# A change to a kernel

A Trainium2 kernel in raw Bass. Each change is traced through the code before it is run; then its result is given, and at the end why.

## The inputs

The reference program's inputs, by name, type and shape:

~~~text
r_numerical_input: float32 [1024, 13]
r_categorical_inputs: int32 [1024, 26]
L0_rec_emb_tables: float32 [26, 12500, 128]
L0_rec_bw0: float32 [512, 13]
L0_rec_bb0: float32 [512]
L0_rec_bw1: float32 [256, 512]
L0_rec_bb1: float32 [256]
L0_rec_bw2: float32 [128, 256]
L0_rec_bb2: float32 [128]
L0_rec_tw0: float32 [1024, 480]
L0_rec_tb0: float32 [1024]
L0_rec_tw1: float32 [1024, 1024]
L0_rec_tb1: float32 [1024]
L0_rec_tw2: float32 [512, 1024]
L0_rec_tb2: float32 [512]
L0_rec_tw3: float32 [256, 512]
L0_rec_tb3: float32 [256]
L0_rec_tw4: float32 [1, 256]
L0_rec_tb4: float32 [1]
~~~

## The kernel

This version passes the check below.

~~~python
from contextlib import ExitStack
import concourse.bass as bass
import concourse.mybir as mybir
F32 = mybir.dt.float32
F32R = mybir.dt.float32r
I32 = mybir.dt.int32
ALU = mybir.AluOpType
ACT = mybir.ActivationFunctionType
P = 128
B = 1024
TILES = B // P
GROUPS = TILES // 2
N = 2 * P
DENSE = 13
TABLES = 26
D = 128
BOT = (512, 256, 128)
TOP = (1024, 1024, 512, 256)
PAIRS = TABLES * (TABLES + 1) // 2
TOP_IN = D + PAIRS + 1
HALF = TABLES // 2
TURNS = (4, 3, 3, 3)
TURN0 = tuple(sum(TURNS[:q]) for q in range(4))
NT = 2 * len(TURNS)
SLOT = 32
QUAD = 4
QROWS = P // QUAD
SPANS = 4
SPAN = QROWS // SPANS
PER_BANK = 4
SMALL = 14
SMALL_HALF = SMALL // 2
def big_column(c, r):
    return 18 - r + 4 * c
def small_place():
    place = []
    for c in range(3):
        for r in range(4):
            j, at = 11 + r - 4 * c, 32 * r + big_column(c, r)
            place.append((j, c, at))
            if c == 2 and r < 2:
                place.append((2 - r, c, at + j))
    return place
SMALL_PLACE = small_place()
KCH = (4, 8, 8, 4)
STAGE = 1024
STAGES = 3
W_OFF = [sum(KCH[m] * TOP[m] for m in range(n)) for n in range(4)]
W_COLS = W_OFF[3] + KCH[3] * TOP[3]
LOADS = W_COLS // STAGE
BOT_BLOCKS = [(n, m) for n in range(3) for m in range(BOT[n] // P)]
TOP_BLOCKS = [(n, m) for n in range(4) for m in range(TOP[n] // P)]
HID = len(TOP_BLOCKS) - TOP[3] // P
NB = len(TOP_BLOCKS) + 1
BOT_PARTS = GROUPS
BOT_N = B // BOT_PARTS
BOT_NB = len(BOT_BLOCKS) * BOT_PARTS
PART0 = [0, 8, 16]
VECS = (4, 2, 1, 8, 8, 4, 2, 2)
V_BOT = (0, 4, 6)
V_TOP = (7, 15, 23, 27)
V_LAST = 29
def tile_units(d):
    return [("turn", d, c) for c in range(NT)] + [("dots", d, s) for s in range(SPANS)]
LEAD = 6
PACE = 26
def group_order(units):
    order = []
    units = list(units)
    now = due = 0
    for i, (n, _) in enumerate(TOP_BLOCKS):
        order.append(("block", i))
        now += 3 * KCH[n]
        if i == HID - 1:
            order.append(("split",))
        while units and now >= due:
            unit = units.pop(0)
            order.append(unit)
            if unit[0] == "turn":
                now += TURNS[unit[2] % 4]
                due += PACE
                if unit[2] == NT - 1:
                    due = now + 1
            else:
                now += 2 * SPAN
                due = now + 1 if unit[2] == 1 else now
    return order + units + [("last",)]
PAIR_UNITS = tile_units(0) + tile_units(1)
ORDER = group_order(PAIR_UNITS[LEAD:] + [("turn", 2, c) for c in range(LEAD)])
NEXT_LAST_ORDER = group_order(PAIR_UNITS[LEAD:])
LAST_ORDER = [("block", i) for i in range(len(TOP_BLOCKS))] + [("last",)]
def start_order():
    units = tile_units(0) + tile_units(1) + [("turn", 2, c) for c in range(LEAD)]
    blocks = [4, 1, 1, 1, 4, 1, 1, 1] + [0] * SPANS + [0, 0, 4, 1, 1, 1, 0, 0] + [0] * SPANS + [4, 1, 1, 1] + [0] * (LEAD - 4)
    order, b = [], 0
    for n, unit in enumerate(units):
        for _ in range(blocks[n]):
            order.append(("bottom", *divmod(b, len(BOT_BLOCKS))))
            b += 1
        order.append(unit)
        if n < LOADS:
            order.append(("weights", n))
    return order + [("split",)]
START_ORDER = start_order()
def build(nc, xT, idx, tables, bw0, bw1, bw2, w0, w1, w2, w3, vecs, last_bias, out):
    with ExitStack() as ctx:
        def sb(name, shape, dt, stack=ctx):
            return stack.enter_context(nc.sbuf_tensor(name, shape, dt))
        def sem(name):
            return ctx.enter_context(nc.semaphore(name))
        w_hi = sb("w_hi", [P, W_COLS], F32R)
        w_lo = sb("w_lo", [P, W_COLS], F32R)
        bottom = sb("bottom", [P, B], F32)
        ident = sb("ident", [P, P], F32)
        vec = sb("vec", [P, sum(VECS)], F32)
        bias4 = sb("bias4", [P, 1], F32)
        rows_of = sb("rows_of", [P, TILES * TABLES], I32)
        rows_now = sb("rows_now", [P, 2, TABLES], I32)
        gathered = sb("gathered", [P, HALF, D], F32)
        vT = sb("vT", [P, QROWS, QUAD, SLOT], F32)
        pairs = sb("pairs", [P, 3, 2, P], F32)
        relu = sb("relu", [P, 2, N], F32)
        y = sb("y", [P, TILES], F32)
        dots_j = sb("dots_j", [32 + SMALL_HALF, SMALL_HALF, P], F32)
        with ExitStack() as first:
            idx_raw = sb("idx_raw", [P, TILES * TABLES], I32, first)
            idx_wrap = sb("idx_wrap", [P, TILES * TABLES], I32, first)
            x_in = sb("x_in", [DENSE, B], F32, first)
            bw0_sb = sb("bw0_sb", [DENSE, BOT[0]], F32, first)
            bw1_sb = sb("bw1_sb", [P, BOT[0] // P, BOT[1]], F32, first)
            bw2_sb = sb("bw2_sb", [P, BOT[1] // P, BOT[2]], F32, first)
            hb0 = sb("hb0", [P, BOT[0] // P, BOT_N], F32, first)
            hb1 = sb("hb1", [P, BOT[1] // P, BOT_N], F32, first)
            stage = sb("stage", [P, STAGES, STAGE], F32, first)
        h_a = sb("h_a", [P, 8, 2, N], F32R)
        h_b = sb("h_b", [P, 8, 2, N], F32R)
        acc = ctx.enter_context(nc.psum_tensor("acc", [P, 2, 512], F32))
        turned = ctx.enter_context(nc.psum_tensor("turned", [P, 2, 512], F32))
        dots = ctx.enter_context(nc.psum_tensor("dots", [P, 2, 2, 512], F32))
        small_in = sem("small_in")
        idx_in = sem("idx_in")
        stage_in = [sem(f"stage_in{s}") for s in range(STAGES)]
        w_hi_done = sem("w_hi_done")
        w_lo_done = sem("w_lo_done")
        ident_zero = sem("ident_zero")
        ident_done = sem("ident_done")
        base_done = sem("base_done")
        idx_steps = sem("idx_steps")
        rows_copied = sem("rows_copied")
        rows_in = [sem(f"rows_in{q}") for q in range(len(TURNS))]
        part_free = sem("part_free")
        turn_done = sem("turn_done")
        vT_act = sem("vT_act")
        vT_dve = sem("vT_dve")
        vT_pads = sem("vT_pads")
        vT_bottom = sem("vT_bottom")
        span_done = sem("span_done")
        span_act = sem("span_act")
        span_dve = sem("span_dve")
        pairs_zero = sem("pairs_zero")
        pairs_in = sem("pairs_in")
        x_hi_done = sem("x_hi_done")
        x_lo_done = sem("x_lo_done")
        block_done = sem("block_done")
        block_read = sem("block_read")
        part_done = sem("part_done")
        y_out = sem("y_out")
        def w_part(w, n, k, m):
            at = W_OFF[n] + k * TOP[n] + m * P
            return w[:, at:at + P]
        def rows_of_group(g):
            return bass.ds(g * N, N)
        def layer_in(n):
            return (h_b, h_a, h_b, h_a)[n]
        def out_of(n):
            return (h_a, h_b, h_a)[n]
        block = ctx.enter_context(nc.Block())
        @block.sync
        def _(sp):
            sp.dma_start(idx_raw[:], idx).then_inc(idx_in, 16)
            sp.dma_start(x_in[:], xT).then_inc(small_in, 16)
            sp.dma_start(bw0_sb[:], bw0).then_inc(small_in, 16)
            sp.dma_start(vec[:], vecs).then_inc(small_in, 16)
            sp.dma_start(bw1_sb[:], bw1.rearrange("(k p) o -> p k o", p=P)).then_inc(small_in, 16)
            sp.dma_start(bw2_sb[:], bw2.rearrange("(k p) o -> p k o", p=P)).then_inc(small_in, 16)
            sp.dma_start(bias4[:], last_bias.to_broadcast([P, 1])).then_inc(small_in, 16)
            def load_weights(n):
                s = n % STAGES
                if n >= STAGES:
                    sp.wait_ge(w_lo_done, n - STAGES + 1)
                layer = max(m for m in range(4) if W_OFF[m] <= n * STAGE)
                src = (w0, w1, w2, w3)[layer]
                chunks = STAGE // TOP[layer]
                k = (n * STAGE - W_OFF[layer]) // TOP[layer]
                sp.dma_start(stage[:, s, :].rearrange("p (k o) -> p k o", k=chunks),
                             src[k * P:(k + chunks) * P, :].rearrange("(k p) o -> p k o", p=P)
                             ).then_inc(stage_in[s], 16)
            def move_pairs(t, d):
                sp.wait_ge(span_act, SPANS * (t + 1))
                sp.wait_ge(span_dve, SPANS * (t + 1))
                for j, c, at in SMALL_PLACE:
                    lower = j <= SMALL_HALF
                    sp.dma_start(pairs[at:at + j, c, d, :],
                                 dots_j[32 * lower:32 * lower + j, (j - 1) % SMALL_HALF, :]
                                 ).then_inc(pairs_in, 16)
            for n in range(LOADS - 1):
                load_weights(n)
            move_pairs(0, 0)
            load_weights(LOADS - 1)
            move_pairs(1, 1)
            with sp.Fori(1, GROUPS) as g:
                for d in range(2):
                    move_pairs(2 * g + d, d)
            sp.wait_ge(block_read, BOT_NB + NB * GROUPS)
            sp.dma_start(out.rearrange("(p t) o -> p (t o)", p=P), y[:]).then_inc(y_out, 16)
            sp.wait_ge(y_out, 16)
        @block.gpsimd
        def _(pool):
            nc.gpsimd.iota(rows_of[:], [[0, TILES], [tables.shape[0] // TABLES, TABLES]],
                           base=0, channel_multiplier=0).then_inc(base_done, 1)
            nc.gpsimd.memset(ident[:], 0.0).then_inc(ident_zero, 1)
            pool.wait_ge(ident_zero, 1)
            nc.gpsimd.affine_select(out=ident[:], in_=ident[:], compare_op=ALU.not_equal, fill=1.0, base=0,
                                    pattern=[[-1, P]], channel_multiplier=1).then_inc(ident_done, 1)
            def take_rows(t, d):
                nc.gpsimd.tensor_copy(rows_now[:, d, :], rows_of[:, bass.ds(t * TABLES, TABLES)]
                                      ).then_inc(rows_copied, 1)
            def gather(t, d, half, first_use=False):
                for q, n in enumerate(TURNS):
                    if not first_use:
                        pool.wait_ge(turn_done, NT * t + 4 * half + q - 3)
                        pool.sem_inc(part_free, 1)
                    for e in range(TURN0[q], TURN0[q] + n):
                        c = HALF * half + e
                        nc.gpsimd.indirect_dma_start(
                            gathered[:, e, :], None, tables,
                            bass.IndirectOffsetOnAxis(ap=rows_now[:, d, c:c + 1], axis=0)
                        ).then_inc(rows_in[q], 16)
            pool.wait_ge(idx_steps, 4)
            take_rows(0, 0)
            take_rows(1, 1)
            pool.wait_ge(rows_copied, 2)
            gather(0, 0, 0, first_use=True)
            gather(0, 0, 1)
            for half in range(2):
                gather(1, 1, half)
            with pool.Fori(1, TILES // 2) as k:
                for q, n in enumerate(TURNS):
                    pool.wait_ge(rows_in[q], 16 * n * 2 * 2 * k)
                for d in range(2):
                    take_rows(2 * k + d, d)
                pool.wait_ge(rows_copied, 2 * (k + 1))
                for d in range(2):
                    for half in range(2):
                        gather(2 * k + d, d, half)
        @block.tensor
        def _(pe):
            def products(out_ap, terms, done):
                for n, (lhsT, rhs) in enumerate(terms):
                    last = nc.tensor.matmul(out_ap, lhsT, rhs, start=(n == 0), stop=(n == len(terms) - 1))
                last.then_inc(done, 1)
            def bottom_block(h, i):
                n, m = BOT_BLOCKS[i]
                b = len(BOT_BLOCKS) * h + i
                if b >= 2:
                    pe.wait_ge(block_read, b - 1)
                if m == 0 and b > 0:
                    pe.wait_ge(block_read, b)
                o = slice(m * P, (m + 1) * P)
                if n == 0:
                    terms = [(bw0_sb[:, o], x_in[:, h * BOT_N:(h + 1) * BOT_N])]
                elif n == 1:
                    terms = [(bw1_sb[:, k, o], hb0[:, k, :]) for k in range(BOT[0] // P)]
                else:
                    terms = [(bw2_sb[:, k, o], hb1[:, k, :]) for k in range(BOT[1] // P)]
                products(acc[:, b % 2, 0:BOT_N], terms, block_done)
            def turn(t, c, first_use=False):
                q, half = c % 4, c // 4
                pe.wait_ge(rows_in[q], 16 * TURNS[q] * (2 * t + half + 1))
                if not first_use:
                    pe.wait_ge(vT_act if c % 2 else vT_dve, 4 * t + c // 2)
                for e in range(TURNS[q]):
                    last = nc.tensor.transpose(turned[:, c % 2, e * P:(e + 1) * P],
                                               gathered[:, TURN0[q] + e, :], ident[:])
                last.then_inc(turn_done, 1)
            def span(t, s, first_use=False):
                if s == 0:
                    pe.wait_ge(vT_act, 4 * (t + 1))
                    pe.wait_ge(vT_dve, 4 * (t + 1))
                    pe.wait_ge(vT_bottom, t + 1)
                if not first_use:
                    pe.wait_ge(span_act, SPANS * t + s - 1)
                    pe.wait_ge(span_dve, SPANS * t + s - 1)
                for e in range(SPAN):
                    a = SPAN * s + e
                    at = (e % PER_BANK) * QUAD * TABLES
                    last = nc.tensor.matmul(dots[:, s % 2, e // PER_BANK, at:at + QUAD * TABLES],
                                            vT[:, a].rearrange("p q n -> p (q n)"), vT[:, a, :, 1:TABLES + 1],
                                            start=True, stop=True)
                last.then_inc(span_done, 1)
            def top_block(g, i):
                n, m = TOP_BLOCKS[i]
                pe.wait_ge(block_read, BOT_NB + NB * g + i - 1)
                h = layer_in(n)
                for k in range(KCH[n]):
                    if m == 0 and n == 0 and k < 2:
                        pe.wait_ge(x_lo_done, 2 * g + k + 1)
                    if m == 0 and n > 0:
                        pe.wait_ge(part_done, HID * g + PART0[n - 1] + k + 1)
                    for f, (w, part) in enumerate(((w_hi, 0), (w_hi, 1), (w_lo, 0))):
                        last = nc.tensor.matmul(acc[:, i % 2, 0:N], w_part(w, n, k, m), h[:, k, part, 0:N],
                                                start=(k == 0 and f == 0), stop=(k == KCH[n] - 1 and f == 2))
                last.then_inc(block_done, 1)
            def last_layer(g):
                pe.wait_ge(block_read, BOT_NB + NB * g + NB - 1)
                for d in range(2):
                    for k in range(TOP[3] // P):
                        last = nc.tensor.matmul(acc[:, 1, d:d + 1], relu[:, k, d * P:(d + 1) * P],
                                                vec[:, V_LAST + k:V_LAST + k + 1],
                                                start=(k == 0), stop=(k == TOP[3] // P - 1))
                last.then_inc(block_done, 1)
            pe.wait_ge(small_in, 16 * 6)
            pe.wait_ge(ident_done, 1)
            pe.wait_ge(vT_pads, 1)
            for step in START_ORDER:
                if step[0] == "bottom":
                    bottom_block(*step[1:])
                if step[0] == "turn":
                    turn(step[1], step[2], first_use=(step[1] == 0 and step[2] < 2))
                if step[0] == "dots":
                    span(step[1], step[2], first_use=(step[1] == 0 and step[2] < 2))
            pe.wait_ge(w_lo_done, LOADS)
            def run_group(order, g, t):
                for step in order:
                    if step[0] == "turn":
                        turn(t + step[1], step[2])
                    if step[0] == "dots":
                        span(t + step[1], step[2])
                    if step[0] == "block":
                        top_block(g, step[1])
                    if step[0] == "last":
                        last_layer(g)
            with pe.Fori(0, GROUPS - 2) as g:
                run_group(ORDER, g, 2 * g + 2)
            run_group(NEXT_LAST_ORDER, GROUPS - 2, TILES - 2)
            run_group(LAST_ORDER, GROUPS - 1, TILES)
        def copy_turn(engine_copy, t, c):
            q, half = c % 4, c // 4
            first_slot = 1 + HALF * half + TURN0[q]
            return engine_copy(vT[:, :, :, first_slot:first_slot + TURNS[q]].rearrange("p a q n -> p n q a"),
                               turned[:, c % 2, 0:TURNS[q] * P].rearrange("p (n q a) -> p n q a", q=QUAD, a=QROWS))
        def dots_of(g, rows, s, columns):
            return dots[32 * g:32 * g + rows, s % 2, :, 0:PER_BANK * QUAD * TABLES].rearrange(
                "p b (a q j) -> p b a q j", a=PER_BANK, q=QUAD)[:, :, :, g, columns]
        def copy_big(engine_copy, s, g, r, d):
            rows = big_column(2, r)
            b0 = g * QROWS + s * SPAN
            dst = pairs[32 * r:32 * r + rows, :, d, b0:b0 + SPAN].rearrange("p c (b a) -> p b a c", a=PER_BANK)
            return engine_copy(dst, dots_of(g, rows, s, slice(big_column(0, r) - 1, rows, 4)))
        def copy_small(engine_copy, s, g, lower):
            rows = SMALL_HALF if lower else SMALL
            b0 = g * QROWS + s * SPAN
            first = 0 if lower else SMALL_HALF
            dst = dots_j[32 * lower:32 * lower + rows, :, b0:b0 + SPAN].rearrange("p j (b a) -> p b a j", a=PER_BANK)
            return engine_copy(dst, dots_of(g, rows, s, slice(first, first + SMALL_HALF)))
        SPAN_ACT = (0,)
        SPAN_DVE = (1, 2, 3)
        def copy_span(engine_copy, s, quadrants, d):
            for g in quadrants:
                for lower in (True, False):
                    copy_small(engine_copy, s, g, lower)
                for r in range(4):
                    last = copy_big(engine_copy, s, g, r, d)
            return last
        @block.scalar
        def _(act):
            def bottom_block(h, i):
                n, m = BOT_BLOCKS[i]
                b = len(BOT_BLOCKS) * h + i
                act.wait_ge(block_done, b + 1)
                dst = bottom[:, h * BOT_N:(h + 1) * BOT_N] if n == 2 else (hb0, hb1)[n][:, m, :]
                nc.scalar.activation(dst, acc[:, b % 2, 0:BOT_N], ACT.Relu,
                                     bias=vec[:, V_BOT[n] + m:V_BOT[n] + m + 1]).then_inc(block_read, 1)
            def weights_high(n):
                act.wait_ge(stage_in[n % STAGES], 16 * (n // STAGES + 1))
                nc.scalar.copy(w_hi[:, n * STAGE:(n + 1) * STAGE], stage[:, n % STAGES, :]
                               ).then_inc(w_hi_done, 1)
            def turn(t, c):
                if c == NT - 1:
                    act.wait_ge(turn_done, NT * t + c + 1)
                    nc.scalar.copy(vT[:, :, :, 0].rearrange("p a q -> p q a"),
                                   bottom[:, bass.ds(t * P, P)].rearrange("p (q a) -> p q a", q=QUAD)
                                   ).then_inc(vT_bottom, 1)
                if c % 2:
                    act.wait_ge(turn_done, NT * t + c + 1)
                    copy_turn(nc.scalar.copy, t, c).then_inc(vT_act, 1)
            def span(t, s, d, first_use=False):
                if s == 0 and not first_use:
                    act.wait_ge(pairs_in, 16 * SMALL * t)
                    if not isinstance(t, int):
                        act.wait_ge(x_lo_done, t - d)
                act.wait_ge(span_done, SPANS * t + s + 1)
                copy_span(nc.scalar.copy, s, SPAN_ACT, d).then_inc(span_act, 1)
            def split_input(g):
                nc.scalar.copy(h_b[:, 0, 0, 0:N], bottom[:, rows_of_group(g)]).then_inc(x_hi_done, 1)
                act.wait_ge(pairs_in, 16 * SMALL * 2 * (g + 1))
                act.wait_ge(span_dve, SPANS * 2 * (g + 1))
                nc.scalar.copy(h_b[:, 1:4, 0, 0:N], pairs[:].rearrange("p c d b -> p c (d b)")).then_inc(x_hi_done, 1)
            def top_block(g, i):
                n, m = TOP_BLOCKS[i]
                bias = vec[:, V_TOP[n] + m:V_TOP[n] + m + 1]
                act.wait_ge(block_done, BOT_NB + NB * g + i + 1)
                if i < HID:
                    if i >= 2:
                        act.wait_ge(part_done, HID * g + i - 1)
                    nc.scalar.activation(relu[:, i % 2, 0:N], acc[:, i % 2, 0:N], ACT.Relu, bias=bias)
                    nc.scalar.activation(out_of(n)[:, m, 0, 0:N], acc[:, i % 2, 0:N], ACT.Relu, bias=bias
                                         ).then_inc(block_read, 1)
                else:
                    act.wait_ge(part_done, HID * g + min(i - 1, HID))
                    nc.scalar.activation(relu[:, i % 2, 0:N], acc[:, i % 2, 0:N], ACT.Relu, bias=bias
                                         ).then_inc(block_read, 1)
            def last_layer(g):
                act.wait_ge(block_done, BOT_NB + NB * (g + 1))
                nc.scalar.activation(y[:, bass.ds(2 * g, 2)], acc[:, 1, 0:2], ACT.Identity,
                                     bias=bias4[:, 0:1]).then_inc(block_read, 1)
            act.wait_ge(small_in, 16 * 6)
            for step in START_ORDER:
                if step[0] == "bottom":
                    bottom_block(*step[1:])
                if step[0] == "weights":
                    weights_high(step[1])
                if step[0] == "turn":
                    if step[1:] == (0, NT - 1):
                        act.wait_ge(block_read, len(BOT_BLOCKS))
                    turn(*step[1:])
                if step[0] == "dots":
                    if step[1:] == (0, 0):
                        act.wait_ge(pairs_zero, 1)
                    span(step[1], step[2], step[1], first_use=(step[1] == 0))
                if step[0] == "split":
                    act.wait_ge(block_read, BOT_NB)
                    act.wait_ge(w_lo_done, LOADS)
                    split_input(0)
            def run_group(order, g, t):
                for step in order:
                    if step[0] == "turn":
                        turn(t + step[1], step[2])
                    if step[0] == "dots":
                        span(t + step[1], step[2], step[1])
                    if step[0] == "split":
                        split_input(g + 1)
                    if step[0] == "block":
                        top_block(g, step[1])
                    if step[0] == "last":
                        last_layer(g)
            with act.Fori(0, GROUPS - 2) as g:
                run_group(ORDER, g, 2 * g + 2)
            run_group(NEXT_LAST_ORDER, GROUPS - 2, TILES - 2)
            run_group(LAST_ORDER, GROUPS - 1, TILES)
        @block.vector
        def _(dve):
            def low_part(out_ap, whole, high, done):
                nc.vector.tensor_tensor(out_ap, whole, high.bitcast(F32), ALU.subtract).then_inc(done, 1)
            def weights_low(n):
                cols = slice(n * STAGE, (n + 1) * STAGE)
                dve.wait_ge(w_hi_done, n + 1)
                low_part(w_lo[:, cols], stage[:, n % STAGES, :], w_hi[:, cols], w_lo_done)
            def turn(t, c):
                if c % 2 == 0:
                    dve.wait_ge(turn_done, NT * t + c + 1)
                    copy_turn(nc.vector.tensor_copy, t, c).then_inc(vT_dve, 1)
            def span(t, s, d, first_use=False):
                if s == 0 and not first_use:
                    dve.wait_ge(pairs_in, 16 * SMALL * t)
                    if not isinstance(t, int):
                        dve.wait_ge(x_lo_done, t - d)
                dve.wait_ge(span_done, SPANS * t + s + 1)
                copy_span(nc.vector.tensor_copy, s, SPAN_DVE, d).then_inc(span_dve, 1)
            def split_input(g):
                dve.wait_ge(x_hi_done, 2 * g + 1)
                low_part(h_b[:, 0, 1, 0:N], bottom[:, rows_of_group(g)], h_b[:, 0, 0, 0:N], x_lo_done)
                dve.wait_ge(x_hi_done, 2 * g + 2)
                low_part(h_b[:, 1:4, 1, 0:N], pairs[:].rearrange("p c d b -> p c (d b)"), h_b[:, 1:4, 0, 0:N], x_lo_done)
            def top_block(g, i):
                if i < HID:
                    n, m = TOP_BLOCKS[i]
                    h = out_of(n)
                    dve.wait_ge(block_read, BOT_NB + NB * g + i + 1)
                    low_part(h[:, m, 1, 0:N], relu[:, i % 2, 0:N], h[:, m, 0, 0:N], part_done)
            vocab = tables.shape[0] // TABLES
            dve.wait_ge(idx_in, 16)
            nc.vector.tensor_scalar(idx_wrap[:], idx_raw[:], 0, vocab, ALU.is_lt, ALU.mult).then_inc(idx_steps, 1)
            dve.wait_ge(idx_steps, 1)
            nc.vector.tensor_tensor(idx_wrap[:], idx_raw[:], idx_wrap[:], ALU.add).then_inc(idx_steps, 1)
            dve.wait_ge(idx_steps, 2)
            nc.vector.tensor_scalar(idx_raw[:], idx_wrap[:], 0, vocab - 1, ALU.max, ALU.min).then_inc(idx_steps, 1)
            dve.wait_ge(idx_steps, 3)
            dve.wait_ge(base_done, 1)
            nc.vector.tensor_tensor(rows_of[:], rows_of[:], idx_raw[:], ALU.add).then_inc(idx_steps, 1)
            nc.vector.memset(vT[:, :, :, TABLES + 1:SLOT], 0.0).then_inc(vT_pads, 1)
            nc.vector.memset(pairs[:], 0.0).then_inc(pairs_zero, 1)
            for step in START_ORDER:
                if step[0] == "weights":
                    weights_low(step[1])
                if step[0] == "turn":
                    turn(*step[1:])
                if step[0] == "dots":
                    if step[1:] == (0, 0):
                        dve.wait_ge(pairs_zero, 1)
                    span(step[1], step[2], step[1], first_use=(step[1] == 0))
                if step[0] == "split":
                    split_input(0)
            def run_group(order, g, t):
                for step in order:
                    if step[0] == "turn":
                        turn(t + step[1], step[2])
                    if step[0] == "dots":
                        span(t + step[1], step[2], step[1])
                    if step[0] == "split":
                        split_input(g + 1)
                    if step[0] == "block":
                        top_block(g, step[1])
            with dve.Fori(0, GROUPS - 2) as g:
                run_group(ORDER, g, 2 * g + 2)
            run_group(NEXT_LAST_ORDER, GROUPS - 2, TILES - 2)
            run_group(LAST_ORDER, GROUPS - 1, TILES)
def kernel(**inputs):
    import numpy as np
    import concourse.bacc as bacc
    from concourse.bass_utils import run_bass_kernel_spmd as run
    a = {k.removeprefix("L0_rec_"): np.asarray(v) for k, v in inputs.items()}
    def by_block(v):
        return v.reshape(-1, P).T
    xT = a["r_numerical_input"].reshape(P, TILES, DENSE).transpose(2, 1, 0).reshape(DENSE, B)
    idx = a["r_categorical_inputs"].reshape(P, TILES * TABLES)
    vecs = np.concatenate([by_block(a[k]) for k in ("bb0", "bb1", "bb2", "tb0", "tb1", "tb2", "tb3")]
                          + [by_block(a["tw4"].reshape(-1))], axis=1)
    pair = np.full((3, P), -1)
    for c in range(3):
        for r in range(4):
            j = big_column(c, r)
            pair[c, 32 * r:32 * r + j] = D + j * (j - 1) // 2 + np.arange(j)
    for j, c, at in SMALL_PLACE:
        pair[c, at:at + j] = D + j * (j - 1) // 2 + np.arange(j)
    pair[np.unravel_index(np.argmin(pair), pair.shape)] = TOP_IN - 1
    feature = np.concatenate([np.arange(D), pair.reshape(-1)])
    w0 = np.zeros((feature.size, TOP[0]), a["tw0"].dtype)
    w0[feature >= 0] = a["tw0"].T[feature[feature >= 0]]
    arrays = {
        "xT": xT, "idx": idx, "tables": a["emb_tables"].reshape(-1, D),
        "bw0": a["bw0"].T, "bw1": a["bw1"].T, "bw2": a["bw2"].T,
        "w0": w0, "w1": a["tw1"].T, "w2": a["tw2"].T, "w3": a["tw3"].T,
        "vecs": vecs, "last_bias": a["tb4"].reshape(1, 1),
    }
    arrays = {k: np.ascontiguousarray(v) for k, v in arrays.items()}
    nc = bacc.Bacc("TRN2", target_bir_lowering=False, num_devices=1)
    args = [nc.dram_tensor(k, v.shape, mybir.dt.from_np(v.dtype), kind="ExternalInput").ap()
            for k, v in arrays.items()]
    out = nc.dram_tensor("out", (B, 1), F32, kind="ExternalOutput").ap()
    build(nc, *args, out)
    return run(nc, [arrays], core_ids=[0]).results[0]["out"]
~~~

## The check

Each version is built for the chip and then run in the instruction-level simulator with its race detector on. The run must end, and the outputs must be finite and agree with the reference within bounds. A version can fail by a data race, a semaphore race, a deadlock, NaN or inf, wrong values, a read of memory that it has not written, or a refusal by the build. The simulator fills memory that was never written with NaN and refuses most reads of bytes that still belong to an earlier tile.

## Change 1, to the kernel above

~~~diff
--- before.py
+++ after.py
@@ -56,6 +56,18 @@
 BOT_N = B // BOT_PARTS
 BOT_NB = len(BOT_BLOCKS) * BOT_PARTS
 PART0 = [0, 8, 16]
+SOLOS = 2
+WIDE = [min(512, o) for o in TOP]
+WIDE_BLOCKS = [(n, m) for n in range(4) for m in range(TOP[n] // WIDE[n])]
+NW = len(WIDE_BLOCKS)
+WIDE0 = [sum(TOP[m] // WIDE[m] for m in range(n)) for n in range(4)]
+NS = WIDE0[3]
+def blocks_before(g):
+    return BOT_NB + NB * (g - 1)
+def parts_before(g):
+    return HID * (g - 1)
+def inputs_before(g):
+    return 2 * SOLOS + 2 * (g - 1)
 VECS = (4, 2, 1, 8, 8, 4, 2, 2)
 V_BOT = (0, 4, 6)
 V_TOP = (7, 15, 23, 27)
@@ -89,18 +101,34 @@
 ORDER = group_order(PAIR_UNITS[LEAD:] + [("turn", 2, c) for c in range(LEAD)])
 NEXT_LAST_ORDER = group_order(PAIR_UNITS[LEAD:])
 LAST_ORDER = [("block", i) for i in range(len(TOP_BLOCKS))] + [("last",)]
+LOADS_FIRST = 12
+WEIGHT_UNITS = tuple(range(12)) + (18, 19, 20, 21, 22)
+SPLIT_UNIT = 52
+def solo_steps(t):
+    steps = [("solo_split", t)]
+    for n in range(4):
+        wides = [i for i, (layer, _) in enumerate(WIDE_BLOCKS) if layer == n]
+        steps += [("wide", t, i) for i in wides] + [("flip", t, i) for i in wides]
+    return steps + [("solo_last", t)]
 def start_order():
-    units = tile_units(0) + tile_units(1) + [("turn", 2, c) for c in range(LEAD)]
-    blocks = [4, 1, 1, 1, 4, 1, 1, 1] + [0] * SPANS + [0, 0, 4, 1, 1, 1, 0, 0] + [0] * SPANS + [4, 1, 1, 1] + [0] * (LEAD - 4)
-    order, b = [], 0
-    for n, unit in enumerate(units):
-        for _ in range(blocks[n]):
-            order.append(("bottom", *divmod(b, len(BOT_BLOCKS))))
-            b += 1
+    units = tile_units(0) + tile_units(1) + tile_units(2) + tile_units(3) + [("turn", 4, c) for c in range(LEAD)]
+    steps = [("bottom", *divmod(b, len(BOT_BLOCKS))) for b in range(BOT_NB)] + solo_steps(0) + solo_steps(1)
+    counts = ([5, 2, 5, 2, 5, 2, 5, 2] + [0, 0, 0, 0]
+              + [0, 0, 0, 0, 0, 2, 2, 1] + [0, 0, 1, 0]
+              + [0, 0, 1, 1, 2, 1, 1, 2] + [0, 0, 2, 0]
+              + [1, 1, 1, 1, 0, 1, 1, 1] + [0, 0, 1, 0]
+              + [2, 2] + [0] * (LEAD - 2))
+    assert len(counts) == len(units) and sum(counts) == len(steps), (len(counts), len(units), sum(counts), len(steps))
+    order, splits = [], iter(range(LOADS))
+    for n, (count, unit) in enumerate(zip(counts, units)):
+        order += steps[:count]
+        steps = steps[count:]
+        if n == SPLIT_UNIT:
+            order.append(("split",))
         order.append(unit)
-        if n < LOADS:
-            order.append(("weights", n))
-    return order + [("split",)]
+        if n in WEIGHT_UNITS:
+            order.append(("weights", next(splits)))
+    return order
 START_ORDER = start_order()
 def build(nc, xT, idx, tables, bw0, bw1, bw2, w0, w1, w2, w3, vecs, last_bias, out):
     with ExitStack() as ctx:
@@ -123,15 +151,20 @@
         y = sb("y", [P, TILES], F32)
         dots_j = sb("dots_j", [32 + SMALL_HALF, SMALL_HALF, P], F32)
         with ExitStack() as first:
-            idx_raw = sb("idx_raw", [P, TILES * TABLES], I32, first)
-            idx_wrap = sb("idx_wrap", [P, TILES * TABLES], I32, first)
+            hb0 = sb("hb0", [P, BOT[0] // P, BOT_N], F32, first)
             x_in = sb("x_in", [DENSE, B], F32, first)
+            sb("place_of_stage", [P, STAGES, STAGE], F32, first)
             bw0_sb = sb("bw0_sb", [DENSE, BOT[0]], F32, first)
             bw1_sb = sb("bw1_sb", [P, BOT[0] // P, BOT[1]], F32, first)
             bw2_sb = sb("bw2_sb", [P, BOT[1] // P, BOT[2]], F32, first)
-            hb0 = sb("hb0", [P, BOT[0] // P, BOT_N], F32, first)
             hb1 = sb("hb1", [P, BOT[1] // P, BOT_N], F32, first)
-            stage = sb("stage", [P, STAGES, STAGE], F32, first)
+            idx_raw = sb("idx_raw", [P, TILES * TABLES], I32, first)
+            idx_wrap = sb("idx_wrap", [P, TILES * TABLES], I32, first)
+        with ExitStack() as second:
+            s_a = sb("s_a", [P, 8, 2, P], F32R, second)
+            stage = sb("stage", [P, STAGES, STAGE], F32, second)
+            s_b = sb("s_b", [P, 8, 2, P], F32R, second)
+            wide = sb("wide", [P, 2, 512], F32, second)
         h_a = sb("h_a", [P, 8, 2, N], F32R)
         h_b = sb("h_b", [P, 8, 2, N], F32R)
         acc = ctx.enter_context(nc.psum_tensor("acc", [P, 2, 512], F32))
@@ -164,6 +197,14 @@
         block_done = sem("block_done")
         block_read = sem("block_read")
         part_done = sem("part_done")
+        wide_done = sem("wide_done")
+        wide_copied = sem("wide_copied")
+        flip_done = sem("flip_done")
+        flip_hi = sem("flip_hi")
+        flip_relu = sem("flip_relu")
+        flip_lo = sem("flip_lo")
+        solo_done = sem("solo_done")
+        solo_y = sem("solo_y")
         y_out = sem("y_out")
         def w_part(w, n, k, m):
             at = W_OFF[n] + k * TOP[n] + m * P
@@ -174,6 +215,10 @@
             return (h_b, h_a, h_b, h_a)[n]
         def out_of(n):
             return (h_a, h_b, h_a)[n]
+        def solo_in(n):
+            return (s_b, s_a, s_b, s_a)[n]
+        def solo_out(n):
+            return (s_a, s_b, s_a)[n]
         block = ctx.enter_context(nc.Block())
         @block.sync
         def _(sp):
@@ -203,15 +248,16 @@
                     sp.dma_start(pairs[at:at + j, c, d, :],
                                  dots_j[32 * lower:32 * lower + j, (j - 1) % SMALL_HALF, :]
                                  ).then_inc(pairs_in, 16)
-            for n in range(LOADS - 1):
+            for n in range(LOADS_FIRST):
                 load_weights(n)
             move_pairs(0, 0)
-            load_weights(LOADS - 1)
+            for n in range(LOADS_FIRST, LOADS):
+                load_weights(n)
             move_pairs(1, 1)
             with sp.Fori(1, GROUPS) as g:
                 for d in range(2):
                     move_pairs(2 * g + d, d)
-            sp.wait_ge(block_read, BOT_NB + NB * GROUPS)
+            sp.wait_ge(block_read, blocks_before(GROUPS))
             sp.dma_start(out.rearrange("(p t) o -> p (t o)", p=P), y[:]).then_inc(y_out, 16)
             sp.wait_ge(y_out, 16)
         @block.gpsimd
@@ -300,25 +346,64 @@
                 last.then_inc(span_done, 1)
             def top_block(g, i):
                 n, m = TOP_BLOCKS[i]
-                pe.wait_ge(block_read, BOT_NB + NB * g + i - 1)
+                if isinstance(g, int) and g == 1 and i < 2:
+                    pe.wait_ge(block_read, BOT_NB)
+                    pe.wait_ge(solo_y, SOLOS)
+                else:
+                    pe.wait_ge(block_read, blocks_before(g) + i - 1)
                 h = layer_in(n)
                 for k in range(KCH[n]):
                     if m == 0 and n == 0 and k < 2:
-                        pe.wait_ge(x_lo_done, 2 * g + k + 1)
+                        pe.wait_ge(x_lo_done, inputs_before(g) + k + 1)
                     if m == 0 and n > 0:
-                        pe.wait_ge(part_done, HID * g + PART0[n - 1] + k + 1)
+                        pe.wait_ge(part_done, parts_before(g) + PART0[n - 1] + k + 1)
                     for f, (w, part) in enumerate(((w_hi, 0), (w_hi, 1), (w_lo, 0))):
                         last = nc.tensor.matmul(acc[:, i % 2, 0:N], w_part(w, n, k, m), h[:, k, part, 0:N],
                                                 start=(k == 0 and f == 0), stop=(k == KCH[n] - 1 and f == 2))
                 last.then_inc(block_done, 1)
             def last_layer(g):
-                pe.wait_ge(block_read, BOT_NB + NB * g + NB - 1)
+                pe.wait_ge(block_read, blocks_before(g + 1) - 1)
                 for d in range(2):
                     for k in range(TOP[3] // P):
                         last = nc.tensor.matmul(acc[:, 1, d:d + 1], relu[:, k, d * P:(d + 1) * P],
                                                 vec[:, V_LAST + k:V_LAST + k + 1],
                                                 start=(k == 0), stop=(k == TOP[3] // P - 1))
                 last.then_inc(block_done, 1)
+            def wide_block(t, i):
+                n, m = WIDE_BLOCKS[i]
+                if i >= 2:
+                    pe.wait_ge(flip_relu, NW * t + i - 1)
+                    pe.wait_ge(flip_hi, NS * t + i - 1)
+                elif t == 0:
+                    pe.wait_ge(block_read, BOT_NB)
+                else:
+                    pe.wait_ge(solo_y, t)
+                h = solo_in(n)
+                for k in range(KCH[n]):
+                    if t == 0 and m == 0:
+                        pe.wait_ge(w_lo_done, (W_OFF[n] + k * TOP[n]) // STAGE + 1)
+                    if m == 0 and n == 0 and k < 2:
+                        pe.wait_ge(x_lo_done, 2 * t + k + 1)
+                    if m == 0 and n > 0 and k % 4 == 0:
+                        pe.wait_ge(flip_lo, NS * t + WIDE0[n - 1] + k // 4 + 1)
+                    at = W_OFF[n] + k * TOP[n] + m * WIDE[n]
+                    for f, (part, w) in enumerate(((0, w_hi), (0, w_lo), (1, w_hi))):
+                        last = nc.tensor.matmul(acc[:, i % 2, 0:WIDE[n]], h[:, k, part, :], w[:, at:at + WIDE[n]],
+                                                start=(k == 0 and f == 0), stop=(k == KCH[n] - 1 and f == 2))
+                last.then_inc(wide_done, 1)
+            def flip(t, i):
+                pe.wait_ge(wide_copied, NW * t + i + 1)
+                for c in range(WIDE[WIDE_BLOCKS[i][0]] // P):
+                    last = nc.tensor.transpose(acc[:, i % 2, c * P:(c + 1) * P], wide[:, i % 2, c * P:(c + 1) * P],
+                                               ident[:])
+                last.then_inc(flip_done, 1)
+            def solo_last(t):
+                pe.wait_ge(flip_relu, NW * (t + 1))
+                for k in range(TOP[3] // P):
+                    last = nc.tensor.matmul(acc[:, 0, 0:1], relu[:, 0, k * P:(k + 1) * P],
+                                            vec[:, V_LAST + k:V_LAST + k + 1],
+                                            start=(k == 0), stop=(k == TOP[3] // P - 1))
+                last.then_inc(solo_done, 1)
             pe.wait_ge(small_in, 16 * 6)
             pe.wait_ge(ident_done, 1)
             pe.wait_ge(vT_pads, 1)
@@ -329,7 +414,12 @@
                     turn(step[1], step[2], first_use=(step[1] == 0 and step[2] < 2))
                 if step[0] == "dots":
                     span(step[1], step[2], first_use=(step[1] == 0 and step[2] < 2))
-            pe.wait_ge(w_lo_done, LOADS)
+                if step[0] == "wide":
+                    wide_block(*step[1:])
+                if step[0] == "flip":
+                    flip(*step[1:])
+                if step[0] == "solo_last":
+                    solo_last(step[1])
             def run_group(order, g, t):
                 for step in order:
                     if step[0] == "turn":
@@ -340,7 +430,7 @@
                         top_block(g, step[1])
                     if step[0] == "last":
                         last_layer(g)
-            with pe.Fori(0, GROUPS - 2) as g:
+            with pe.Fori(1, GROUPS - 2) as g:
                 run_group(ORDER, g, 2 * g + 2)
             run_group(NEXT_LAST_ORDER, GROUPS - 2, TILES - 2)
             run_group(LAST_ORDER, GROUPS - 1, TILES)
@@ -397,8 +487,11 @@
             def span(t, s, d, first_use=False):
                 if s == 0 and not first_use:
                     act.wait_ge(pairs_in, 16 * SMALL * t)
-                    if not isinstance(t, int):
-                        act.wait_ge(x_lo_done, t - d)
+                    if isinstance(t, int) and t < 4:
+                        if t >= 2:
+                            act.wait_ge(x_lo_done, 2 * (t - 1))
+                    else:
+                        act.wait_ge(x_lo_done, t - d + 2 * SOLOS - 2)
                 act.wait_ge(span_done, SPANS * t + s + 1)
                 copy_span(nc.scalar.copy, s, SPAN_ACT, d).then_inc(span_act, 1)
             def split_input(g):
@@ -409,21 +502,45 @@
             def top_block(g, i):
                 n, m = TOP_BLOCKS[i]
                 bias = vec[:, V_TOP[n] + m:V_TOP[n] + m + 1]
-                act.wait_ge(block_done, BOT_NB + NB * g + i + 1)
+                act.wait_ge(block_done, blocks_before(g) + i + 1)
                 if i < HID:
                     if i >= 2:
-                        act.wait_ge(part_done, HID * g + i - 1)
+                        act.wait_ge(part_done, parts_before(g) + i - 1)
                     nc.scalar.activation(relu[:, i % 2, 0:N], acc[:, i % 2, 0:N], ACT.Relu, bias=bias)
                     nc.scalar.activation(out_of(n)[:, m, 0, 0:N], acc[:, i % 2, 0:N], ACT.Relu, bias=bias
                                          ).then_inc(block_read, 1)
                 else:
-                    act.wait_ge(part_done, HID * g + min(i - 1, HID))
+                    act.wait_ge(part_done, parts_before(g) + min(i - 1, HID))
                     nc.scalar.activation(relu[:, i % 2, 0:N], acc[:, i % 2, 0:N], ACT.Relu, bias=bias
                                          ).then_inc(block_read, 1)
             def last_layer(g):
-                act.wait_ge(block_done, BOT_NB + NB * (g + 1))
+                act.wait_ge(block_done, blocks_before(g + 1))
                 nc.scalar.activation(y[:, bass.ds(2 * g, 2)], acc[:, 1, 0:2], ACT.Identity,
                                      bias=bias4[:, 0:1]).then_inc(block_read, 1)
+            def solo_split(t):
+                nc.scalar.copy(s_b[:, 0, 0, :], bottom[:, t * P:(t + 1) * P]).then_inc(x_hi_done, 1)
+                act.wait_ge(pairs_in, 16 * SMALL * (t + 1))
+                act.wait_ge(span_dve, SPANS * (t + 1))
+                nc.scalar.copy(s_b[:, 1:4, 0, :], pairs[:, :, t, :]).then_inc(x_hi_done, 1)
+            def wide_block(t, i):
+                act.wait_ge(wide_done, NW * t + i + 1)
+                if NW * t + i >= 2:
+                    act.wait_ge(flip_done, NW * t + i - 1)
+                nc.scalar.copy(wide[:, i % 2, 0:WIDE[WIDE_BLOCKS[i][0]]],
+                               acc[:, i % 2, 0:WIDE[WIDE_BLOCKS[i][0]]]).then_inc(wide_copied, 1)
+            def flip(t, i):
+                n, m = WIDE_BLOCKS[i]
+                if i < NS:
+                    act.wait_ge(flip_done, NW * t + i + 1)
+                    for c in range(WIDE[n] // P):
+                        k = m * WIDE[n] // P + c
+                        last = nc.scalar.activation(solo_out(n)[:, k, 0, :], acc[:, i % 2, c * P:(c + 1) * P], ACT.Relu,
+                                                    bias=vec[:, V_TOP[n] + k:V_TOP[n] + k + 1])
+                    last.then_inc(flip_hi, 1)
+            def solo_last(t):
+                act.wait_ge(solo_done, t + 1)
+                nc.scalar.activation(y[:, t:t + 1], acc[:, 0, 0:1], ACT.Identity,
+                                     bias=bias4[:, 0:1]).then_inc(solo_y, 1)
             act.wait_ge(small_in, 16 * 6)
             for step in START_ORDER:
                 if step[0] == "bottom":
@@ -437,11 +554,20 @@
                 if step[0] == "dots":
                     if step[1:] == (0, 0):
                         act.wait_ge(pairs_zero, 1)
-                    span(step[1], step[2], step[1], first_use=(step[1] == 0))
+                    span(step[1], step[2], step[1] % 2, first_use=(step[1] == 0))
+                if step[0] == "solo_split":
+                    if step[1] == 0:
+                        act.wait_ge(block_read, BOT_NB)
+                    solo_split(step[1])
+                if step[0] == "wide":
+                    wide_block(*step[1:])
+                if step[0] == "flip":
+                    flip(*step[1:])
+                if step[0] == "solo_last":
+                    solo_last(step[1])
                 if step[0] == "split":
-                    act.wait_ge(block_read, BOT_NB)
                     act.wait_ge(w_lo_done, LOADS)
-                    split_input(0)
+                    split_input(1)
             def run_group(order, g, t):
                 for step in order:
                     if step[0] == "turn":
@@ -454,7 +580,7 @@
                         top_block(g, step[1])
                     if step[0] == "last":
                         last_layer(g)
-            with act.Fori(0, GROUPS - 2) as g:
+            with act.Fori(1, GROUPS - 2) as g:
                 run_group(ORDER, g, 2 * g + 2)
             run_group(NEXT_LAST_ORDER, GROUPS - 2, TILES - 2)
             run_group(LAST_ORDER, GROUPS - 1, TILES)
@@ -473,21 +599,47 @@
             def span(t, s, d, first_use=False):
                 if s == 0 and not first_use:
                     dve.wait_ge(pairs_in, 16 * SMALL * t)
-                    if not isinstance(t, int):
-                        dve.wait_ge(x_lo_done, t - d)
+                    if isinstance(t, int) and t < 4:
+                        if t >= 2:
+                            dve.wait_ge(x_lo_done, 2 * (t - 1))
+                    else:
+                        dve.wait_ge(x_lo_done, t - d + 2 * SOLOS - 2)
                 dve.wait_ge(span_done, SPANS * t + s + 1)
                 copy_span(nc.vector.tensor_copy, s, SPAN_DVE, d).then_inc(span_dve, 1)
             def split_input(g):
-                dve.wait_ge(x_hi_done, 2 * g + 1)
+                dve.wait_ge(x_hi_done, inputs_before(g) + 1)
                 low_part(h_b[:, 0, 1, 0:N], bottom[:, rows_of_group(g)], h_b[:, 0, 0, 0:N], x_lo_done)
-                dve.wait_ge(x_hi_done, 2 * g + 2)
+                dve.wait_ge(x_hi_done, inputs_before(g) + 2)
                 low_part(h_b[:, 1:4, 1, 0:N], pairs[:].rearrange("p c d b -> p c (d b)"), h_b[:, 1:4, 0, 0:N], x_lo_done)
             def top_block(g, i):
                 if i < HID:
                     n, m = TOP_BLOCKS[i]
                     h = out_of(n)
-                    dve.wait_ge(block_read, BOT_NB + NB * g + i + 1)
+                    dve.wait_ge(block_read, blocks_before(g) + i + 1)
                     low_part(h[:, m, 1, 0:N], relu[:, i % 2, 0:N], h[:, m, 0, 0:N], part_done)
+            def solo_split(t):
+                dve.wait_ge(x_hi_done, 2 * t + 1)
+                low_part(s_b[:, 0, 1, :], bottom[:, t * P:(t + 1) * P], s_b[:, 0, 0, :], x_lo_done)
+                dve.wait_ge(x_hi_done, 2 * t + 2)
+                low_part(s_b[:, 1:4, 1, :], pairs[:, :, t, :], s_b[:, 1:4, 0, :], x_lo_done)
+            def flip(t, i):
+                n, m = WIDE_BLOCKS[i]
+                chunks = WIDE[n] // P
+                k0 = m * chunks
+                if i == 0 and t > 0:
+                    dve.wait_ge(solo_done, t)
+                dve.wait_ge(flip_done, NW * t + i + 1)
+                for c in range(chunks):
+                    v = V_TOP[n] + k0 + c
+                    last = nc.vector.tensor_scalar(relu[:, c // 2, c % 2 * P:(c % 2 + 1) * P], acc[:, i % 2, c * P:(c + 1) * P],
+                                                   vec[:, v:v + 1], 0.0, ALU.add, ALU.max)
+                last.then_inc(flip_relu, 1)
+                if i < NS:
+                    dve.wait_ge(flip_hi, NS * t + i + 1)
+                    dve.wait_ge(flip_relu, NW * t + i + 1)
+                    low_part(solo_out(n)[:, k0:k0 + chunks, 1, :],
+                             relu[:].rearrange("p s (c b) -> p (s c) b", b=P)[:, 0:chunks, :],
+                             solo_out(n)[:, k0:k0 + chunks, 0, :], flip_lo)
             vocab = tables.shape[0] // TABLES
             dve.wait_ge(idx_in, 16)
             nc.vector.tensor_scalar(idx_wrap[:], idx_raw[:], 0, vocab, ALU.is_lt, ALU.mult).then_inc(idx_steps, 1)
@@ -508,9 +660,13 @@
                 if step[0] == "dots":
                     if step[1:] == (0, 0):
                         dve.wait_ge(pairs_zero, 1)
-                    span(step[1], step[2], step[1], first_use=(step[1] == 0))
+                    span(step[1], step[2], step[1] % 2, first_use=(step[1] == 0))
+                if step[0] == "solo_split":
+                    solo_split(step[1])
+                if step[0] == "flip":
+                    flip(*step[1:])
                 if step[0] == "split":
-                    split_input(0)
+                    split_input(1)
             def run_group(order, g, t):
                 for step in order:
                     if step[0] == "turn":
@@ -521,7 +677,7 @@
                         split_input(g + 1)
                     if step[0] == "block":
                         top_block(g, step[1])
-            with dve.Fori(0, GROUPS - 2) as g:
+            with dve.Fori(1, GROUPS - 2) as g:
                 run_group(ORDER, g, 2 * g + 2)
             run_group(NEXT_LAST_ORDER, GROUPS - 2, TILES - 2)
             run_group(LAST_ORDER, GROUPS - 1, TILES)
~~~

### Trace

1. Hunks, in order.
- Constants: SOLOS=2, WIDE=(512,512,512,256), WIDE_BLOCKS of 2+2+1+1 so NW=6, WIDE0=(0,2,4,5), NS=5, and base functions for `block_*`, `part_done` and `x_*` counts.
- `start_order`: 54 units (tiles 0 to 3, six turns of tile 4), 28 bottom steps and 2x14 solo steps, 17 weight units, split before unit 52.
- SBUF: `first` is reordered with a filler; `second` holds `s_a`, `stage`, `s_b`, `wide` under `h_a`/`h_b`.
- Eight semaphores for the solo path; helpers `solo_in`, `solo_out`.
- SP: 12 loads, move 0, 5 loads, move 1; the final wait is rebased.
- PE: rebased waits; new `wide_block`, `flip`, `solo_last` on `acc` banks 0 and 1; Fori starts at 1.
- ACT: rebased waits; new split, wide copy, flip to `solo_out` high, `y` column.
- DVE: rebased waits; new split, flip to `relu`, low parts.

2. Schedule counts. Bottom blocks: BOT_NB=7*4=28; the first row of counts sums to 28. The other rows sum to 6, 10, 8, 4, in all 56, equal to 28+28. Lengths are 48+6=54. LOADS=17408/1024=17 and WEIGHT_UNITS has 12+5=17. The assert holds.

3. Memory overlay, in bytes from the start of the shared region. `second`: s_a 0-8192, stage 8192-20480, s_b 20480-28672, wide 28672-32768. `first`: hb0 0-4096, x_in to 8192, filler 8192-20480, bw0 to 22528, bw1 to 26624, bw2 to 27648, hb1 to 29696, idx_raw to 30528, idx_wrap to 31360. `h_a` is 0-16384, `h_b` 16384-32768. The peak stays 32768, so space does not grow.

4. Does stage traffic hit live bottom data? No: stage lies exactly on the filler. Does `s_b` overwrite bw1 early? ACT runs `act.wait_ge(block_read, BOT_NB)` before `solo_split(0)`. `s_a` is written after `flip_done`, which follows wide 0, which waits `block_read` 28. `wide` over idx_raw comes after `wide_done` 1, which hangs on DVE's `x_lo_done`, later on DVE than `idx_steps` 4. Closed.

5. Solo positions. Tile 0: split and wide 0 before unit 17, wide 1 and flip 0 before 18, flip 1 before 19, wide 2 before 22, and so on to the last before 31. Tile 1: split and wide 0 before 34, last before 49. The split of group 1 comes before 52.

6. Weights: wide(0,0) waits `w_lo_done` 1 to 4; wide(0,2) 5 to 12; wide(0,4) 13 to 16; wide(0,5) 17. Weight units 0 to 11 and 18 to 22 precede them. Load 11 waits `w_lo_done` 9, produced at unit 8; move 0 needs spans of units 8 to 11; load 16 waits 14, produced at unit 19; move 1 needs units 20 to 23. `solo_split(1)` at 34 waits `pairs_in` 448. No cycle.

7. Pairs reuse: tile 2 writes d=0 after `x_lo_done` 2; tile 3 writes d=1 after 4. In the Fori, g=1, t=4+d, the wait is t-d+2=6, met by split_input(1) (4+2). At t=6+d it is 8, met by split_input(2). `solo_split(0)` waits `pairs_in` 224; can move 1 supply part of it? Move 1 needs `span_act` 8, and span(1,0) itself waits 224. Closed.

8. Group 1 over the old bytes. Split writes h_b chunks 0 to 3, 16384-24576: stage slot 2 and s_b chunks 0 to 3. ACT has waited `w_lo_done` 17 and `wide_done` 12. PE's wide(1,4) waited `flip_lo` 8 and 9, so DVE's reads are over too. Closed.

9. Does the special case in PE `top_block` run? `g` in `pe.Fori(1, GROUPS - 2)` is a loop variable, so `isinstance(g, int)` might be taken as presumably false, which this code does not settle; if it is false, the wait is only 28+0-1=27 for i=0. Bank 0 was last read by ACT's `solo_last(1)`. The first matmul also waits `x_lo_done` 5, which DVE issues after `x_hi_done` 5, which ACT issues after that read. The Trainium skill's PSUM page says ScalarE's queue is strict FIFO. Closed.

10. `wide_block` reuse: i=2 waits `flip_relu` 1 and `flip_hi` 1. Bank 0 in `solo_last(0)`: ACT's flip 4 read is covered because wide 5 waits `flip_lo` 5, after DVE's wait on `flip_hi` 5; DVE's read by `flip_relu` 6. The `wide` slots: copy i waits `flip_done` i-1, so the transpose of i-2 is over. PE transpose writes the bank after `wide_copied`. Closed.

11. Now the two readers of one flipped bank, t=0, i=0. PE's four transposes fill `acc[:, 0, 0:512]` and raise `flip_done` to 1. ACT: `act.wait_ge(flip_done, NW * t + i + 1)`, value 1, then four activations that read `acc[:, i % 2, c * P:(c + 1) * P]`. DVE: `dve.wait_ge(flip_done, NW * t + i + 1)`, value 1, then four `tensor_scalar` reads of the same slices. Does anything separate them? `dve.wait_ge(flip_hi, ...)` stands only after DVE's reads; ACT never waits `flip_relu`. Both engines read bank 0 in all four quadrants, released by the same increment.

12. Is read against read harmless? There is no byte hazard. But the Trainium skill, PSUM page, says any two engines on one bank and quadrant at once raise PSUM_COLLISION, ScalarE read with VectorE read included, and that colliding readers mostly get wrong data. The kernel before the change kept apart: `copy_span` gives ACT quadrant 0 and DVE quadrants 1 to 3, `turned` alternates banks, and `top_block` has ACT alone read `acc` while DVE takes `relu` from SBUF. The overlap repeats at i=0 to 4 for both tiles; at i=5 only DVE reads.

13. Remaining: DVE flip rewrites `relu` after its own `low_part` read, a read then write on one FIFO engine; its write-then-read is covered by `dve.wait_ge(flip_relu, ...)`. flip(1,0) waits `solo_done` 1. ACT's relu slot 1 write in group 1 follows `wide_done` 12, after `flip_lo` 10. The layout `relu[:, c // 2, c % 2 * P...]` matches the rearranged view and `solo_last`'s reads. SP's last wait is 28+23*3=97... counted as `blocks_before(GROUPS)` it is 28+23*3, equal to three groups; `y` columns 0 and 1 come earlier on ACT. Operands are legal: one PSUM input per DVE instruction, fp32 writes, N of 512.

14. Weighing. Counts, overlays and order close. What remains is the ACT and DVE reads of one acc bank in `flip`, first met at flip(0,0), with nothing ordering them. The check names a PSUM bank conflict among data races. The doubt is whether the detector counts two reads; the chip rule does. The forecast is a bank conflict there.

Verdict before the run: it fails with a data race (chance of passing: 40 in 100).

### Result

The version failed with a data race.

~~~text
PsumBankConflict: PSUM bank conflict (core 0): Activation READ(acc) and the earlier DVE READ(acc) both use PSUM bank 0, partitions 0-31, and nothing orders them: the earlier instruction is DVE instruction #103 and engine Activation is only synchronized with DVE instructions through #99.
Prior Instruction I-4035 : DVE TensorScalarPtr out=[dt.float32@relu_set+384:[[512, 128], [1, 128]]] in=[dt.float32@acc_set+384:[[1024, 128], [1, 128]], dt.float32@vec_set+10:[[31, 128], [1, 1]], 0] op0=AluOpType.add reverse0=False op1=AluOpType.max reverse1=False apply_transpose=False is_tensor_scalar_addr=False is_scalar_tensor_tensor=False is_tensor_tensor_scan=False negate_second_output=False  update:S[flip_relu]++1
Current Instruction I-3251 : ACT Activation wait:S[flip_done]>=1 out=[dt.float32r@s_a_set:[[2048, 128], [1, 128]]] in=[dt.float32@acc_set:[[1024, 128], [1, 128]], dt.float32@vec_set+7:[[31, 128], [1, 1]], 1, 0] func=ActivationFunctionType.Relu 
~~~

## Trying a fix

Step 11 of the trace found this fault. DVE I-4035 is chunk 3 of `flip(0, 0)`: `acc_set+384`, `vec_set+10`, raising `flip_relu`. ACT I-3251 is chunk 0, behind only `flip_done>=1`. ACT is to wait for the flip's own `flip_relu` count before reading bank `i % 2`, for both tiles and for `i` from 0 to 4.

~~~diff
--- before.py
+++ after.py
@@ -533,4 +533,5 @@
                 if i < NS:
                     act.wait_ge(flip_done, NW * t + i + 1)
+                    act.wait_ge(flip_relu, NW * t + i + 1)
                     for c in range(WIDE[n] // P):
                         k = m * WIDE[n] // P + c
~~~

DVE raises `flip_relu` once per flip after its last bank read, so count `NW * t + i + 1` puts every ACT read after it. DVE reaches that increment before it waits `flip_hi`, so no cycle forms; its next increment follows that wait. PE still waits both counts in `wide_block` for `i >= 2` before reusing a bank. `flip(1, 0)` on DVE waits only `solo_done` 1, already behind `flip_relu` 6. The remaining risk is a second fault in the overlays or rebased counts that the conflict hid. Chance of passing: 86 in 100.

The patched version failed with a data race.

~~~text
RaceCondition: Single-core race (core 0)
WRITE(relu) without proper synchronization with prior op READ(relu) which is DVE instruction #104, but this WRITE is only synchronized with DVE instructions through #103.
Prior Instruction I-4048 : DVE TensorTensor wait:S[flip_relu]>=1 out=[dt.float32r@s_a_set+128:[[2048, 128], [256, 4], [1, 128]]] in=[dt.float32@relu_set:[[512, 128], [1, 512]], dt.float32@s_a_set:[[2048, 128], [256, 4], [1, 128]]] op=AluOpType.subtract  update:S[flip_lo]++1
[cut]
~~~

### A second try, on top of the first

The bank conflict is gone; another fault that it hid now shows. Prior I-4048, DVE #104, is `low_part` of `flip(0, 0)`: it waits `flip_relu>=1`, reads all of `relu` and raises `flip_lo`. The writing instruction is cut; it is likely the first `tensor_scalar` of DVE's `flip(0, 1)`, which writes `relu` again behind `flip_done` 2. DVE has waited only for `flip_relu` 1, which is #103; its own `flip_lo` is waited by PE alone, from wide block 2. Step 13 relied on queue order, while `span` waits `x_lo_done` before rewriting `pairs`. The change's `flip` lacks that wait. Before flip `i` of tile `t`, `NS * t + i` low parts stand in front, so DVE must wait `flip_lo` for that count, at every flip after the first.

~~~diff
--- before.py
+++ after.py
@@ -630,4 +630,6 @@
                 if i == 0 and t > 0:
                     dve.wait_ge(solo_done, t)
+                if NS * t + i > 0:
+                    dve.wait_ge(flip_lo, NS * t + i)
                 dve.wait_ge(flip_done, NW * t + i + 1)
                 for c in range(chunks):
~~~

The counts are 1 to 5 for tile 0, where flip 5 waits the low part of flip 4, then 5 to 10 for tile 1. Each is raised by an earlier DVE instruction that needs nothing later, so no deadlock follows. `flip_relu` and `solo_done` already cover the writes before, and `pairs` has its own `x_lo_done` waits. No other same-engine reuse was found in the solo path; an overlay or handover into group 1 may still hide one. Chance of passing: 84 in 100.

The patched version passed the check.

The run confirms the two waits together; the patched version was not run on a chip. The first wait alone failed, and the second was not run alone. The first cures the bank conflict and gives up the overlap of ACT's and DVE's bank reads; ACT's `flip_done` wait is now implied. The second supplies the order asked for on `relu`. The line of the message that names the writing instruction is left out, so the writer is inferred from the code. "waits only `solo_done` 1" is false: `flip(1, 0)` waits `flip_done` 7 too.

## Why change 1 failed

The first rule is on the Trainium skill's PSUM page: ScalarE and VectorE reading one bank and quadrant at once raise `PSUM_COLLISION`, and mostly get wrong data. Before the change, ACT alone read `acc`, and DVE took `relu` from SBUF. A chip would be harmed whenever the two reads overlap; the version was not run on one.

The second fault has its own rule in the check. A write over bytes that an earlier DVE instruction reads must be ordered after that read by a wait or an explicit drain; the detector does not take DVE's queue order for it. Before the change ACT wrote `relu`, and waited for `part_done` from DVE's `low_part` two blocks earlier. On the solo path the change made DVE the writer and carried no such wait into `flip`. The runs do not show whether a chip would be harmed by this read followed by a write on one engine.

The trace in hindsight. Steps 11 and 12 decided the forecast, and they hold. The first message settles the doubt in step 14: the detector counts two reads.

Step 13 went wrong on one point. It closed DVE's rewrite of `relu` after its own `low_part` read as "a read then write on one FIFO engine". The first try's run names that read as the prior op of an unordered write, and the patched version passes with a wait on `flip_lo` there. So "Counts, overlays and order close" in step 14 is false as well.

Another sentence of step 14 is false: the printed check does not name a PSUM bank conflict; it lists only "a data race". The forecast rests on the rule of the skill page instead.

Step 9 says `isinstance` is "presumably false" for the loop variable, a guess about the builder, though the step then closes through `x_lo_done` 5.

To carry over. When a change lets ScalarE and VectorE both consume one matmul or transpose result, check that a semaphore orders their reads or that their bank or quadrant differs; two reads of one bank and quadrant released by one shared increment already conflict. When it also makes one engine both read and rewrite a buffer, look for an explicit drain between the two or for a wait that orders the rewrite after the read, on the read's own increment or on one that is itself ordered after it; the check does not accept queue order in its place.
